# A change to a kernel

A Trainium2 kernel in raw Bass. Each change is traced through the code before it is run; then its result is given, and at the end why.

## The inputs

From the reference program:

~~~python
kernel_name = 'mk_xattn_seq_d4_seqx_r8_bd66a8'
~~~

The reference program's inputs, by name, type and shape:

~~~text
x: float32 [2, 256, 256]
ctx_2048: float32 [2, 512, 256]
mask_BxS2_ik0: int32 [2, 512]
mask_BxS2_bf1: bool [2, 512]
L0_xattn_q_w: float32 [256, 256]
L0_xattn_q_b: float32 [256]
L0_xattn_kv_w: float32 [256, 512]
L0_xattn_kv_b: float32 [512]
L0_xattn_out_w: float32 [256, 256]
L0_xattn_out_b: float32 [256]
L0_xattn_postnorm_w: float32 [256]
L0_xattn_mlp_w1: float32 [256, 1024]
L0_xattn_mlp_b1: float32 [1024]
L0_xattn_mlp_w2: float32 [1024, 256]
L0_xattn_mlp_b2: float32 [256]
L1_xattn_ln1_scale: float32 [256]
L1_xattn_ln1_offset: float32 [256]
L1_xattn_wq1: float32 [256, 2048]
L1_xattn_bq1: float32 [2048]
L1_xattn_wk1: float32 [256, 2048]
L1_xattn_bk1: float32 [2048]
L1_xattn_wv1: float32 [256, 2048]
L1_xattn_bv1: float32 [2048]
L1_xattn_wo1: float32 [2048, 256]
L1_xattn_bo1: float32 [256]
L1_xattn_bias_k1: float32 [1, 1, 16, 128]
L1_xattn_bias_v1: float32 [1, 1, 16, 128]
L1_xattn_ln2_scale: float32 [256]
L1_xattn_ln2_offset: float32 [256]
L1_xattn_wq2: float32 [256, 2048]
L1_xattn_bq2: float32 [2048]
L1_xattn_wk2: float32 [256, 2048]
L1_xattn_bk2: float32 [2048]
L1_xattn_wv2: float32 [256, 2048]
L1_xattn_bv2: float32 [2048]
L1_xattn_wo2: float32 [2048, 256]
L1_xattn_bo2: float32 [256]
L1_xattn_bias_k2: float32 [1, 1, 16, 128]
L1_xattn_bias_v2: float32 [1, 1, 16, 128]
L1_xattn_ln_mlp_scale: float32 [256]
L1_xattn_ln_mlp_offset: float32 [256]
L1_xattn_w_fc1: float32 [256, 1024]
L1_xattn_b_fc1: float32 [1024]
L1_xattn_w_fc2: float32 [1024, 256]
L1_xattn_b_fc2: float32 [256]
L2_xattn_Wq: float32 [256, 256]
L2_xattn_Wk: float32 [256, 256]
L2_xattn_Wv: float32 [256, 256]
L2_xattn_Wo: float32 [256, 256]
L2_xattn_ln_gamma: float32 [256]
L2_xattn_ln_beta: float32 [256]
L2_xattn_gate: float32 [1]
L3_xattn_ln1_w: float32 [256]
L3_xattn_ln1_b: float32 [256]
L3_xattn_q_w: float32 [256, 256]
L3_xattn_q_b: float32 [256]
L3_xattn_k_w: float32 [256, 256]
L3_xattn_k_b: float32 [256]
L3_xattn_v_w: float32 [256, 256]
L3_xattn_v_b: float32 [256]
L3_xattn_cproj_w: float32 [256, 256]
L3_xattn_cproj_b: float32 [256]
L3_xattn_ln2_w: float32 [256]
L3_xattn_ln2_b: float32 [256]
L3_xattn_fc_w: float32 [256, 1024]
L3_xattn_fc_b: float32 [1024]
L3_xattn_proj_w: float32 [1024, 256]
L3_xattn_proj_b: float32 [256]
~~~

## The kernel

This version passes the check below. Parts that the changes do not touch are left out, as marked.

~~~python
from contextlib import ExitStack
import numpy as np
from concourse import mybir
F32 = mybir.dt.float32
F32R = mybir.dt.float32r
I32 = mybir.dt.int32
U8 = mybir.dt.uint8
ALU = mybir.AluOpType
ACT = mybir.ActivationFunctionType
AX = mybir.AxisListType
P = 128
B = 2
Q = 256
S = 512
D = 256
KT = D // P
ROWS = B * Q
RT = ROWS // P
CT = B * S // P
H = 16
DN = D // H
DW = 128
F = 1024
FT = F // P
# ... lines 25 to 28 left out
def raw(ap):
    return ap.bitcast(F32)
class Ring:
    def __init__(self, banks, sem, name):
        self.banks = banks
        self.n = len(banks)
        self.full = sem(f"{name}_full")
        self.hi_done = sem(f"{name}_hi_done")
        self.free = [sem(f"{name}_free{i}") for i in range(self.n)]
# ... lines 38 to 55 left out
class Chain:
    def __init__(self, engine, done):
        self.engine, self.done, self.count = engine, done, 0
# ... lines 59 to 64 left out
        last = nc.vector.bn_stats(stats[:, t, :], rows[:, t, :])
# ... lines 66 to 68 left out
        last = nc.vector.bn_aggr(moments[:, t, :], stats[:, t, :])
# ... lines 70 to 76 left out
class Phase:
    def __init__(self, nc, name):
        self.nc, self.name, self.ctx, self.sems = nc, name, ExitStack(), []
    def __enter__(self):
        self.ctx.__enter__()
        return self
    def __exit__(self, *error):
        self.ctx.__exit__(*error)
        if self.sems and not error[0]:
            self.nc.clear_and_free_semaphores(self.sems)
            self.nc.all_engine_barrier()
    def sb(self, name, shape, dt=F32):
        return self.ctx.enter_context(self.nc.sbuf_tensor(f"{self.name}_{name}", shape, dt))
    def hilo(self, name, shape):
        return self.sb(name + "_hi", shape, F32R), self.sb(name + "_lo", shape, F32R)
    def psum(self, n):
        return [self.ctx.enter_context(self.nc.psum_tensor(f"{self.name}_bank{i}", [P, 512], F32)) for i in range(n)]
    def sem(self, name):
        self.sems.append(self.nc.alloc_semaphore(f"{self.name}_{name}"))
        return self.sems[-1]
    def ring(self, banks):
# ... lines 98 to 104 stand in the diff
        loaded, cleared, ident_ready = ph.sem("loaded"), ph.sem("cleared"), ph.sem("ident_ready")
        block = ph.block()
        jobs = [(keep["ctxT"], ctx_rows, kt, 4 * g) for kt in range(KT) for g in range(CT // 4)]
        jobs += [(keep["latT"], keep["x"], kt, 0) for kt in range(KT)]
        @block.sync
# ... lines 110 to 115 stand in the diff
            pool.wait_ge(cleared, 1)
            nc.gpsimd.affine_select(out=keep["ident"][:, :], in_=keep["ident"][:, :], compare_op=ALU.not_equal, fill=1.0,
                                    base=0, pattern=[[-1, P]], channel_multiplier=1).then_inc(ident_ready, 1)
        @block.tensor
        def _(pe):
            pe.wait_ge(loaded, 32)
            pe.wait_ge(ident_ready, 1)
            for job, (_, rows, kt, t0) in enumerate(jobs):
                ring.wait_bank(pe, job)
                for t in range(4):
                    last = nc.tensor.transpose(ring.bank(job)[:, t * P:(t + 1) * P],
                                               rows[:, t0 + t, kt * P:(kt + 1) * P], keep["ident"][:, :])
                last.then_inc(ring.full, 1)
        @block.scalar
        def _(act):
            for job, (to, _, kt, t0) in enumerate(jobs):
                act.wait_ge(ring.full, job + 1)
                nc.scalar.copy(to[0][:, kt, t0 * P:t0 * P + 512], ring.bank(job)[:, :]).then_inc(ring.hi_done, 1)
        @block.vector
        def _(dve):
            for job, (to, _, kt, t0) in enumerate(jobs):
                dve.wait_ge(ring.hi_done, job + 1)
                nc.vector.tensor_tensor(to[1][:, kt, t0 * P:t0 * P + 512], ring.bank(job)[:, :],
                                        raw(to[0][:, kt, t0 * P:t0 * P + 512]), ALU.subtract).then_inc(ring.freed_by(job), 1)
def narrow_attention(nc, io, keep, cfg):
    name, nk, queries, sources = cfg["name"], cfg["nk"], cfg["queries"], cfg["keys"]
# ... lines 142 to 146 left out
    with Phase(nc, name) as ph:
        w_qkv = ph.sb("w_qkv", [P, 2, 3, 512], F32R)
        w_out = ph.sb("w_out", [P, 2, 2, 512], F32R)
        bias = ph.sb("bias", [P, 8])
        out_bias = ph.sb("out_bias", [P, D])
        gate = ph.sb("gate", [P, 1])
# ... lines 153 to 167 left out
        stage = flat[:, 0:5 * 512].rearrange("p (i n) -> p i n", i=5)
        if cfg["bias_values"]:
# ... lines 170 to 176 left out
            wide_loaded, cols_loaded, spread_clear, spread_ready = ph.sem("wide_loaded"), ph.sem("cols_loaded"), ph.sem("spread_clear"), ph.sem("spread_ready")
# ... lines 178 to 184 left out
        scores = ph.ctx.enter_context(nc.psum_tensor(f"{name}_scores", [P, score_slots, slot_width], F32))
        ring = ph.ring(banks)
        q_dram = nc.dram_tensor(f"{name}_q_dram", [OCTETS, 8, DN, 3, Q], F32).ap()
        k_dram = nc.dram_tensor(f"{name}_k_dram", [OCTETS, 8, DN, 3, nk], F32).ap()
        Q_PARTS, K_PARTS = (0, 1, 0), (0, 0, 1)
        mask_dram = nc.dram_tensor(f"{name}_mask_dram", [1, B, nk], F32).ap()
        written = [ph.sem(f"written{o}") for o in range(OCTETS)]
        loaded, small_loaded = [ph.sem(f"loaded{i}") for i in range(5)], ph.sem("small_loaded")
        bias_loaded, mask_loaded, mask_written = ph.sem("bias_loaded"), ph.sem("mask_loaded"), ph.sem("mask_written")
        w_hi, w_lo = ph.sem("w_hi"), ph.sem("w_lo")
        zeroed, padding_set, mask_ready, gate_ready = ph.sem("zeroed"), ph.sem("padding_set"), ph.sem("mask_ready"), ph.sem("gate_ready")
        cleared = [ph.sem(f"cleared{i}") for i in range(2)]
        stack_loaded = [ph.sem(f"stack_loaded{i}") for i in range(2)]
        scores_full, max_done, exp_done = ph.sem("scores_full"), ph.sem("max_done"), ph.sem("exp_done")
# ... lines 199 to 204 stand in the diff
        key_jobs = {(mt, b): [("k", mt, b, c0, n) for c0, n in ([(0, S)] + ([(S, extra)] if extra else []))]
                    for mt in range(KT) for b in range(B)}
        front = ["rows"] * (KT if cfg["rows"] else 0) + key_jobs[0, 0] + [("q", 0)] + key_jobs[1, 0] + [("q", 1)] + \
                key_jobs[0, 1] + key_jobs[1, 1]
        parts = NormParts(ph, cfg["lnp"]) if cfg["rows"] else None
        v_jobs = [(b, 2 * i) for b in range(B) for i in range(nkt // 2)]
# ... lines 211 to 214 left out
        def key_source(part, kt, b, c0, n):
            src, per = (sources[0], S) if c0 < S else (sources[1], extra)
            at = b * per + (c0 if c0 < S else c0 - S)
            return src[part][:, kt, at:at + n]
        LAG = 3 if nk == S else 2
# ... lines 220 to 223 left out
        for t in range(HEADS):
            if product_before(t) is not None:
                order.append(("V", product_before(t), 0))
                if cfg["bias_values"] and product_before(t) == BIAS_UNIT:
                    order.append(("B", 0, 0))
            order += [("T", t, c) for c in range(tj)]
        order.append(("V", units - 1, 0))
        def slot_scores(m):
            return scores[:, m % score_slots, 0:nk]
        job_of = {what: u0 + i for i, what in enumerate(order)}
        o0 = u0 + len(order)
        by_act = lambda g, c: c % 2 == 0
        unit_copies = lambda unit: [job_of["T", 4 * unit + j, c] for j in range(4) for c in range(tj)]
# ... lines 237 to 243 stand in the diff
                if i == WEIGHTS[1]:
                    if parts:
                        parts.load(sp, io)
                if i == WEIGHTS[2]:
                    sp.dma_start(gate[:, :], io[cfg["gate"]].partition_broadcast(P)).then_inc(small_loaded, 16)
                    sp.dma_start(out_bias[:, :], io[cfg["out_bias"]].partition_broadcast(P)).then_inc(small_loaded, 16)
            if cfg["bias_values"]:
                for i in range(2):
                    sp.dma_start(wide_cols[:, i, :, :], io[f"L1_cols{i + 1}"]).then_inc(cols_loaded, 16)
            def write(o):
                b, kt = divmod(o, KT)
                ring.wait_evacuated(sp, front.index(key_jobs[kt, b][-1]))
                for c, part in enumerate(K_PARTS):
                    heads = k_dram[o, :, :, c, :].rearrange("h r n -> (h r) n")
                    sp.dma_start(heads, raw(kT[part][:, kt, b * nk:(b + 1) * nk])).then_inc(written[o], 16)
                if o == 0:
                    sp.wait_ge(mask_ready, 1)
                    sp.dma_start(mask_dram, raw(mask_row[:, :, :])).then_inc(mask_written, 16)
                ring.wait_evacuated(sp, front.index(("q", kt)))
                for c, part in enumerate(Q_PARTS):
                    heads = q_dram[o, :, :, c, :].rearrange("h r n -> (h r) n")
                    sp.dma_start(heads, raw(qT[part][:, kt, b * Q:(b + 1) * Q])).then_inc(written[o], 16)
            for o in range(OCTETS):
# ... lines 267 to 277 left out
                for a in range(2):
                    row = 64 * a + 48
                    sp.dma_start(raw(k_stack[r][row:row + 1, :, :]),
                                 mask_dram[0:1, b:b + 1, :].broadcast_to([1, 4, nk])).then_inc(stack_loaded[r], 16)
                sp.wait_ge(written[o], 96)
                for a in range(2):
                    rows = slice(64 * a, 64 * a + 48)
                    sp.dma_start(raw(k_stack[r][rows, :, :]), k_dram[o, a:8:2, :, :, :].rearrange("t r c n -> (r c) t n")).then_inc(stack_loaded[r], 16)
                    sp.dma_start(raw(q_stack[r][rows, a, :, :]), q_dram[o, a:8:2, :, :, :].rearrange("t r c n -> (r c) t n")).then_inc(stack_loaded[r], 16)
                if o == 1 and cfg["bias_values"]:
                    for other in range(2, OCTETS):
                        sp.wait_ge(written[other], 96)
                    sp.wait_ge(ring.full, u0)
                    rows = [io[f"L1_wo{i + 1}"].rearrange("(h p) n -> p h n", p=P) for i in range(2)]
                    for part, to in enumerate(wide_parts):
                        n0 = wide_at.index((part, 0))
                        for i in range(2):
# ... lines 295 to 300 stand in the diff
            if parts and not parts.plain:
                parts.root(nc, pool)
                pool.wait_ge(parts.rstd_ready, 1)
            if extra:
                nc.gpsimd.memset(raw(mask_row[:, :, S:nk]), 0.0).then_inc(padding_set, 1)
            pool.wait_ge(mask_ready, 1)
            for r in range(2):
                if r:
                    padding = v[:, :, :].rearrange("p t (h d) -> p t h d", d=32)[:, :, :, DN:32]
                    nc.gpsimd.memset(padding, 0.0).then_inc(padding_set, 1)
                    if cfg["bias_values"]:
                        nc.gpsimd.memset(spread[:, :, :, :], 0.0).then_inc(spread_clear, 1)
                nc.gpsimd.memset(raw(q_stack[r][:, :, :, :]), 0.0).then_inc(zeroed, 1)
                pool.wait_ge(zeroed, r + 1)
                for a in range(2):
                    nc.gpsimd.memset(raw(q_stack[r][64 * a + 32:64 * a + 64, a, :, :]), 1.0).then_inc(cleared[r], 1)
# ... lines 317 to 319 left out
                nc.gpsimd.memset(raw(k_stack[r][:, :, :]), 0.0).then_inc(cleared[r], 1)
# ... lines 321 to 326 left out
        def _(pe):
            for job, item in enumerate(front):
# ... lines 329 to 334 left out
                pe.wait_ge(w_lo, 2 if kind == "q" else 1)
                if kind == "q" and parts:
                    for back in range(KT):
                        ring.wait_evacuated(pe, parts.first + back)
# ... lines 339 to 346 left out
            for i, (b, t0) in enumerate(v_jobs):
                job = v0 + i
                pe.wait_ge(w_lo, 3)
# ... lines 350 to 414 left out
            pe.wait_ge(w_lo, 5)
# ... lines 416 to 428 left out
        def projected(item):
# ... lines 430 to 432 left out
            return [t[:, mt, b * nk + c0:b * nk + c0 + n] for t in kT], n, 2 + mt
        @block.scalar
        def _(act):
            load_table(nc, keep, ACT.Exp)
            if parts and parts.plain:
                parts.scale(nc, act, ring)
# ... lines 439 to 446 stand in the diff
                    continue
                out, n, column = projected(item)
                act.wait_ge(ring.full, job + 1)
# ... lines 450 to 457 stand in the diff
            act.wait_ge(padding_set, 2 if extra else 1)
            for i, (b, t0) in enumerate(v_jobs):
                job = v0 + i
                act.wait_ge(ring.full, job + 1)
                for t in range(2):
                    last = nc.scalar.copy(v[:, b * nkt + t0 + t, :].rearrange("p (h d) -> p h d", h=H)[:, :, 0:DN],
                                          ring.bank(job)[:, t * D:(t + 1) * D].rearrange("p (h d) -> p h d", h=H))
                last.then_inc(ring.freed_by(job), 1)
            def evacuate(t):
                if product_before(t) is not None:
                    high_v(product_before(t))
                    if cfg["bias_values"] and product_before(t) == BIAS_UNIT:
                        job = job_of["B", 0, 0]
                        act.wait_ge(ring.full, job + 1)
                        nc.scalar.copy(keep["bias_values"][:, :, :].rearrange("h i n -> h (i n)"),
# ... lines 473 to 479 left out
            def high_v(unit):
# ... lines 481 to 485 left out
                nc.scalar.activation(attended[0][:, quad, b * Q:(b + 1) * Q], ring.bank(job)[:, 0:Q], ACT.Identity,
                                     bias=bias[:, 4 + quad:5 + quad]).then_inc(ring.hi_done, 1)
            for g in range(HEADS + LAG):
                if g < HEADS:
                    for m in (2 * g, 2 * g + 1):
# ... lines 491 to 494 left out
                        nc.scalar.activation(probs[:, m % probs_slots, :], slot_scores(m), ACT.Exp,
                                             bias=neg_max[:, small:small + 1],
# ... lines 497 to 501 left out
        def _(dve):
            link = Chain(dve, dve_done)
            if parts:
                norm_link = Chain(dve, parts.dve_done)
                parts.normalise(nc, dve, norm_link, keep["x"], 1e-5, True)
                if parts.plain:
# ... lines 508 to 514 stand in the diff
                    nc.vector.tensor_scalar(bias[:, 0:2], bias[:, 0:2], cfg["scale"], None, ALU.mult).then_inc(bias_ready, 1)
                    dve.wait_ge(mask_loaded, 16)
                    if extra:
                        dve.wait_ge(padding_set, 1)
                    nc.vector.tensor_scalar(mask_row[0:1, :, 0:S], mask_raw[0:1, :].rearrange("o (b s) -> o b s", b=B), 0.0, MASKED,
                                            ALU.is_equal, ALU.mult).then_inc(mask_ready, 1)
                if n == 1 and parts and not parts.plain:
                    parts.split(nc, dve, norm_link, ring, queries)
            dve.wait_ge(bias_ready, 1)
            def low(job, nth, out, col, n):
                dve.wait_ge(ring.hi_done, nth + 1)
                nc.vector.scalar_tensor_tensor(out[1], ring.bank(job)[:, 0:n], bias[:, col:col + 1], raw(out[0]),
                                               ALU.add, ALU.subtract).then_inc(ring.freed_by(job), 1)
            for job, item in enumerate(front):
                if item == "rows":
                    continue
                out, n, column = projected(item)
# ... lines 532 to 538 stand in the diff
                for i in range(2):
                    for c in range(4):
                        last = nc.vector.tensor_tensor(spread[:, i, c:H:4, c], wide_cols[:, i, 3, c:H:4],
                                                       wide_cols[:, i, 2, c:H:4], ALU.subtract)
                last.then_inc(spread_ready, 1)
            def low_v(unit):
# ... lines 545 to 548 left out
                low(job_of["V", unit, 0], v0 + unit, [t[:, quad, b * Q:(b + 1) * Q] for t in attended], 4 + quad, Q)
# ... lines 550 to 577 left out
            dve.wait_ge(small_loaded, 32)
# ... lines 579 to 585 left out
            for t in range(RT):
                job = o0 + t
                rows = (keep["x"] if cfg["in_place"] else keep["sum"])[:, t, :]
                dve.wait_ge(ring.full, job + 1)
                nc.vector.scalar_tensor_tensor(rows, ring.bank(job)[:, 0:D], gate[:, 0:1] if cfg["gated"] else 1.0, rows,
                                               ALU.mult, ALU.add).then_inc(ring.freed_by(job), 1)
class NormParts:
    def __init__(self, ph, lnp, tiles=RT, first=0, tag="", place=None):
        sb = place or ph.sb
        self.lnp, self.tiles, self.first = lnp, tiles, first
        self.jobs = [(kt, 4 * g) for kt in range(KT) for g in range(tiles // 4)]
        self.plain = lnp is None
        if self.plain:
            self.whole = sb(tag + "whole", [P, KT, tiles * P])
            self.dve_done = ph.sem(tag + "norm_step")
            return
        self.normed = sb(tag + "normed", [P, tiles, D])
        self.whole = sb(tag + "whole", [P, KT, tiles * P])
        self.stats, self.moments = sb(tag + "stats", [P, tiles, 6]), sb(tag + "moments", [P, tiles, 2])
        self.shifted, self.power, self.rstd = sb(tag + "shifted", [P, tiles]), sb(tag + "power", [P, tiles]), sb(tag + "rstd", [P, tiles])
        self.scale_shift = sb(tag + "scale_shift", [P, 4])
        self.cols_loaded, self.power_set = ph.sem(tag + "cols_loaded"), ph.sem(tag + "power_set")
        self.shifted_ready, self.rstd_ready, self.normed_ready = ph.sem(tag + "shifted_ready"), ph.sem(tag + "rstd_ready"), ph.sem(tag + "normed_ready")
        self.dve_done = ph.sem(tag + "norm_step")
    def load(self, sp, io):
        if self.plain:
            return
        sp.dma_start(self.scale_shift[:, :], io[self.lnp]).then_inc(self.cols_loaded, 16)
# ... lines 614 to 620 left out
    def statistics(self, nc, link, rows, eps, centred):
        if self.plain:
            return
        row_statistics(nc, link, rows, self.tiles, self.stats, self.moments, self.shifted, eps,
                       centred).then_inc(self.shifted_ready, 1)
# ... lines 626 to 637 left out
    def transpose(self, nc, pe, ring, keep):
        if not self.plain:
            pe.wait_ge(self.normed_ready, 1)
        rows = keep["x"] if self.plain else self.normed
# ... lines 642 to 647 left out
    def scale(self, nc, act, ring):
        if not self.plain:
            act.wait_ge(self.cols_loaded, 16)
        for job, (kt, t0) in enumerate(self.jobs, self.first):
            act.wait_ge(ring.full, job + 1)
            if self.plain:
                nc.scalar.copy(self.whole[:, kt, t0 * P:t0 * P + 512], ring.bank(job)[:, :]).then_inc(ring.hi_done, 1)
                continue
            nc.scalar.activation(self.whole[:, kt, t0 * P:t0 * P + 512], ring.bank(job)[:, :], ACT.Identity,
                                 bias=self.scale_shift[:, 2 + kt:3 + kt],
                                 scale=self.scale_shift[:, kt:kt + 1]).then_inc(ring.hi_done, 1)
    def split(self, nc, dve, link, ring, out):
        for job, (kt, t0) in enumerate(self.jobs, self.first):
# ... lines 661 to 663 left out
            nc.vector.tensor_tensor(lo, whole, raw(hi), ALU.subtract).then_inc(ring.freed_by(job), 1)
def mlp(nc, io, keep, cfg):
    with Phase(nc, cfg["name"]) as ph:
        parts = NormParts(ph, cfg["lnp"])
        stage = ph.sb("stage", [P, 8, 512])
        w = ph.hilo("w", [P, 8, 512])
        b1 = ph.sb("b1", [P, FT])
        b2 = ph.sb("b2", [P, D])
        hT = ph.hilo("hT", [P, KT, ROWS])
        activated = ph.sb("activated", [P, 4, ROWS])
        hidden = ph.hilo("hidden", [P, FT, ROWS])
        fold = BiasKeyFold(ph) if cfg["fold"] else None
        if cfg["context"]:
            context = NormParts(ph, cfg["context_lnp"], CT, first=KT + FT, tag="context_")
            context_rows, context_loaded = ph.sb("context_rows", [P, CT, D]), ph.sem("context_loaded")
        ring = ph.ring(ph.psum(4))
        loaded = [ph.sem(f"loaded{i}") for i in range(4)]
        small_loaded, w_hi, w_lo = ph.sem("small_loaded"), ph.sem("w_hi"), ph.sem("w_lo")
# ... lines 682 to 685 left out
        rows = keep[cfg["rows"]]
        up0 = KT
        fold_job = up0 + FT
        down0 = up0 + FT + (len(context.jobs) if cfg["context"] else 0) + (1 if fold else 0)
        turn_job = down0 + RT - 1
        def down_job(t):
            return down0 + t + (1 if fold and t == RT - 1 else 0)
        @block.sync
        def _(sp):
            parts.load(sp, io)
            for i in range(4):
                sp.dma_start(stage[:, 2 * i:2 * i + 2, :], io[cfg["w"]][:, 2 * i:2 * i + 2, :]).then_inc(loaded[i], 16)
            sp.dma_start(b1[:, :], io[cfg["b1"]]).then_inc(small_loaded, 16)
            sp.dma_start(b2[:, :], io[cfg["b2"]].partition_broadcast(P)).then_inc(small_loaded, 16)
            if fold:
                fold.load_cols(sp, io)
                fold.load(sp, io)
# ... lines 703 to 708 stand in the diff
                    sp.dma_start(io["out"].rearrange("b (t p) d -> p (b t) d", p=P)[:, t, :], keep["x"][:, t, :]).then_inc(stored, 16)
                sp.wait_ge(stored, 16 * RT)
        @block.gpsimd
        def _(pool):
            if fold:
                nc.gpsimd.memset(fold.spread[:, :, :, :], 0.0).then_inc(fold.clear, 1)
            parts.root(nc, pool)
            if cfg["context"]:
                context.root(nc, pool)
        @block.tensor
        def _(pe):
            parts.transpose(nc, pe, ring, keep)
            for m in range(FT):
# ... lines 722 to 725 left out
                pe.wait_ge(w_lo, 4)
# ... lines 727 to 733 left out
            if fold:
                ring.wait_bank(pe, fold_job)
                fold.multiply(nc, pe, ring.bank(fold_job)).then_inc(ring.full, 1)
            pe.wait_ge(w_lo, 8)
            for t in range(RT):
                if fold and t == RT - 1:
                    ring.wait_evacuated(pe, fold_job)
                    ring.wait_bank(pe, turn_job)
                    fold.turn(nc, ring.bank(turn_job), keep["ident"][:, :]).then_inc(ring.full, 1)
# ... lines 743 to 751 left out
        def _(act):
            load_table(nc, keep, cfg["gelu"])
            for i in range(8):
                act.wait_ge(loaded[i // 2], 16)
                nc.scalar.copy(w[0][:, i, :], stage[:, i, :]).then_inc(w_hi, 1)
                if i == 3:
                    parts.scale(nc, act, ring)
            act.wait_ge(small_loaded, 32)
            for m in range(FT):
# ... lines 761 to 764 left out
                nc.scalar.activation(activated[:, m % 4, :], ring.bank(job)[:, :], cfg["gelu"],
                                     bias=b1[:, m:m + 1]).then_inc(ring.hi_done, 1)
            if cfg["context"]:
                context.scale(nc, act, ring)
            if fold:
                act.wait_ge(ring.full, fold_job + 1)
                nc.scalar.copy(fold.rows[:, :], ring.bank(fold_job)[:, :]).then_inc(ring.freed_by(fold_job), 1)
# ... lines 772 to 776 left out
        def _(dve):
            link = Chain(dve, parts.dve_done)
            parts.normalise(nc, dve, link, rows, cfg["eps"], cfg["centred"])
            for i in range(8):
                dve.wait_ge(w_hi, i + 1)
                nc.vector.tensor_tensor(w[1][:, i, :], stage[:, i, :], raw(w[0][:, i, :]), ALU.subtract).then_inc(w_lo, 1)
                if i == 3:
                    parts.split(nc, dve, link, ring, hT)
            dve.wait_ge(small_loaded, 32)
# ... lines 786 to 788 left out
            for m in range(FT):
# ... lines 790 to 792 left out
                nc.vector.tensor_tensor(hidden[1][:, m, :], activated[:, m % 4, :], raw(hidden[0][:, m, :]),
                                        ALU.subtract).then_inc(ring.freed_by(job), 1)
# ... lines 795 to 809 left out
class BiasKeyFold:
    def __init__(self, ph):
        self.wq = [ph.sb(f"fold_wq{i}", [P, H, D]) for i in range(2)]
        self.cols = [ph.sb(f"fold_cols{i}", [P, 4, H]) for i in range(2)]
        self.spread = ph.sb("fold_spread", [P, 2, H, 32])
        self.rows = ph.sb("fold_rows", [P, 2 * D])
        self.loaded = [ph.sem(f"fold_loaded{i}") for i in range(2)]
        self.cols_loaded, self.clear, self.ready = ph.sem("fold_cols_loaded"), ph.sem("fold_clear"), ph.sem("fold_ready")
    def load_cols(self, sp, io):
        for i in range(2):
            sp.dma_start(self.cols[i][:, :, :], io[f"L1_cols{i + 1}"]).then_inc(self.cols_loaded, 16)
    def load(self, sp, io):
        for i in range(2):
            sp.dma_start(self.wq[i][:, :, :], io[f"L1_wqT{i + 1}"]).then_inc(self.loaded[i], 16)
    def spread_keys(self, nc, dve):
        dve.wait_ge(self.cols_loaded, 32)
        dve.wait_ge(self.clear, 1)
        for i in range(2):
            for c in range(4):
                last = nc.vector.tensor_copy(self.spread[:, i, c:H:4, c], self.cols[i][:, 1, c:H:4])
        last.then_inc(self.ready, 1)
    def multiply(self, nc, pe, bank):
        pe.wait_ge(self.ready, 1)
        for i in range(2):
            pe.wait_ge(self.loaded[i], 16)
            for c in range(4):
                for j in range(4):
                    h = 4 * j + c
                    last = nc.tensor.matmul(bank[32 * j:32 * j + 32, i * D:(i + 1) * D], self.spread[:, i, h, :],
                                            self.wq[i][:, h, :], start=c == 0, stop=c == 3)
        return last
    def turn(self, nc, bank, ident):
# ... lines 842 to 848 stand in the diff
    UN = 2 * B
    GL = PAIRS * UN
    SK = S // P
    scale = float(DW) ** -0.5
    QS = [("q", 0), ("q", 1)]
    KV = [("k", 0, 0), ("k", 0, 1), ("k", 1, 0), ("k", 1, 1)] + [("v", t) for t in range(0, CT, 2)]
    PROJ = QS + KV
    def share(p, u):
        if p == PAIRS:
            return KV[2 * u:2 * u + 2]
        if p == PAIRS + 1:
# ... lines 860 to 866 stand in the diff
        k = [ph.hilo(f"k{j}", [P, 2, B * S]) for j in range(2)]
        v = [ph.hilo(f"v{j}", [P, CT, 2 * DW]) for j in range(2)]
        cols = [ph.sb(f"cols{i}", [P, 4, H]) for i in range(LAYERS)]
        bk = [ph.sb(f"bk{i}", [P, H]) for i in range(LAYERS)]
        out_bias = [ph.sb(f"out_bias{i}", [P, D]) for i in range(LAYERS)]
        bias_product = [ph.sb(f"bias_product{i}", [P, H]) for i in range(LAYERS)]
        probs = ph.sb("probs", [P, 2, 2, S])
        probsT = [ph.hilo(f"probsT{j}", [P, 2 * SK * P]) for j in range(2)]
        attended = [ph.hilo(f"attended{j}", [P, Q]) for j in range(2)]
# ... lines 876 to 914 left out
        parts = [NormParts(ph, f"L1_ln{i + 1}p", first=job_of["norm0", i], tag=f"of{i}_",
                           place=lambda what, shape: norm_place(what[4:], shape)) for i in range(LAYERS)]
        parts[1].scale_shift = ph.sb("scale_shift_again", [P, 4])
        ones = ph.sb("ones", [P, P])
        banks = ph.psum(4)
        scores = ph.ctx.enter_context(nc.psum_tensor(f"{name}_scores", [P, 2, S], F32))
        sums = ph.ctx.enter_context(nc.psum_tensor(f"{name}_sums", [P, RT, D], F32))
        ring = ph.ring(banks)
        loaded, small_loaded = [ph.sem(f"loaded{j}") for j in range(2)], ph.sem("small_loaded")
        pool_done, w_ready, wo_ready = ph.sem("pool_done"), ph.sem("w_ready"), ph.sem("wo_ready")
# ... lines 925 to 931 stand in the diff
        def unit(g):
            p, u = divmod(g, UN)
# ... lines 934 to 948 stand in the diff
                if p >= 2:
                    sp.wait_ge(wo_ready, p - 1)
                sp.dma_start(stage[p % 2][:, :], io[f"L1_w{p // PAIRS + 1}"][p % PAIRS]).then_inc(loaded[p % 2], 16)
        @block.gpsimd
        def _(pool):
# ... lines 954 to 958 left out
            for p in range(ALL):
                j = p % 2
                if p:
                    pool.wait_ge(loaded[j], 16 * (p // 2 + p % 2))
                    link(nc.gpsimd.tensor_scalar(stage[j][:, 0:512], stage[j][:, 0:512], scale, 1.0, ALU.mult, ALU.mult))
# ... lines 964 to 966 left out
                    nc.gpsimd.tensor_tensor(w[j][1][:, :], stage[j][:, 0:1536], raw(w[j][0][:, :]),
                                            ALU.subtract).then_inc(w_ready, 1)
                else:
                    pool.wait_ge(first_loaded[3], 16)
# ... lines 971 to 976 left out
                nc.gpsimd.tensor_tensor(wo[j][1][:, :, :].rearrange("p h n -> p (h n)"), part,
                                        raw(wo[j][0][:, :, :]).rearrange("p h n -> p (h n)"), ALU.subtract).then_inc(wo_ready, 1)
        @block.tensor
        def _(pe):
# ... lines 981 to 1044 left out
            def bias_products(layer):
                ring.wait_evacuated(pe, job_of["bias", layer])
                for t in range(RT):
                    last = nc.tensor.matmul(sums[:, t, :], bias_probsT[:, t * P:(t + 1) * P], keep["bias_values"][:, layer, :],
                                            start=False, stop=True, skip_group_check=True)
                last.then_inc(sums_full, 1)
            def queries(layer):
# ... lines 1052 to 1060 left out
                pe.wait_ge(cols_scaled, LAYERS)
# ... lines 1062 to 1119 left out
        def _(act):
            load_table(nc, keep, ACT.Exp)
            def high(job, out, column, n=512):
                act.wait_ge(ring.full, job + 1)
                source = ring.bank(job)[:, 0:n]
                if column is None:
                    nc.scalar.copy(out, source).then_inc(ring.hi_done, 1)
                else:
                    nc.scalar.activation(out, source, ACT.Identity, bias=column).then_inc(ring.hi_done, 1)
            for c in FIRST_ORDER[:3]:
                act.wait_ge(first_loaded[c], 16)
                nc.scalar.mul(w[0][0][:, c * 512:(c + 1) * 512], stage[0][:, c * 512:(c + 1) * 512],
                              1.0 if c else scale).then_inc(first_hi, 1)
                if c == FIRST_ORDER[0]:
                    parts[0].scale(nc, act, ring)
            act.wait_ge(small_loaded, 48 * LAYERS)
            for layer in range(LAYERS):
# ... lines 1137 to 1142 left out
                act.wait_ge(cols_scaled, LAYERS)
# ... lines 1144 to 1147 left out
                nc.scalar.mul(keep["bias_scores"][:, :, :].rearrange("p t h -> p (t h)"), ring.bank(job)[:, 0:RT * H],
                              scale).then_inc(ring.hi_done, 1)
                for gl in range(GL + 1):
# ... lines 1151 to 1163 left out
                    else:
                        job = job_of["bias", layer]
                        act.wait_ge(ring.full, job + 1)
                        nc.scalar.copy(bias_probsT[:, :], ring.bank(job)[:, :]).then_inc(ring.freed_by(job), 1)
# ... lines 1168 to 1171 left out
        def _(dve):
            link = Chain(dve, dve_done)
            highs = [0]
            def low(job, out, column, n=512):
                highs[0] += 1
                dve.wait_ge(ring.hi_done, highs[0])
                source = ring.bank(job)[:, 0:n]
                if column is None:
                    nc.vector.tensor_tensor(out[1], source, raw(out[0]), ALU.subtract).then_inc(ring.freed_by(job), 1)
                else:
                    nc.vector.scalar_tensor_tensor(out[1], source, column, raw(out[0]), ALU.add,
                                                   ALU.subtract).then_inc(ring.freed_by(job), 1)
            def low_weights(n, c):
                dve.wait_ge(first_hi, n)
                part = np.s_[:, c * 512:(c + 1) * 512]
                nc.vector.scalar_tensor_tensor(w[0][1][part], stage[0][part], 1.0 if c else scale, raw(w[0][0][part]),
                                               ALU.mult, ALU.subtract).then_inc(first_lo, 1)
            def split_norm(layer):
                norm = parts[layer]
                for job, (kt, t0) in enumerate(norm.jobs, norm.first):
# ... lines 1192 to 1195 left out
                    nc.vector.tensor_tensor(lo, whole, raw(hi), ALU.subtract).then_inc(ring.freed_by(job), 1)
            for layer in range(LAYERS):
# ... lines 1198 to 1205 left out
                if layer == 0:
# ... lines 1207 to 1210 left out
                    dve.wait_ge(small_loaded, 48 * LAYERS)
# ... lines 1212 to 1214 left out
                    for i in range(LAYERS):
                        nc.vector.tensor_scalar(cols[i][:, 0, :], cols[i][:, 0, :], scale, None, ALU.mult).then_inc(cols_scaled, 1)
# ... lines 1217 to 1222 left out
                dve.wait_ge(cols_scaled, LAYERS)
# ... lines 1224 to 1231 left out
                for gl in range(GL + 1):
# ... lines 1233 to 1261 left out
                    if gl:
                        j, hh, b, h = unit(g - 1)
                        low(job_of["V", g - 1], both(attended[(g - 1) % 2], np.s_[:, :]), cols[layer][:, 2, h:h + 1], Q)
            dve.wait_ge(sums_full, LAYERS)
            for t in range(RT):
                nc.vector.tensor_tensor(keep["x"][:, t, :], sums[:, t, :], keep["x"][:, t, :], ALU.add)
def program(nc, io):
    with ExitStack() as ctx:
        def sb(name, shape, dt=F32):
            return ctx.enter_context(nc.sbuf_tensor(name, shape, dt))
        keep = {"x": sb("x_rows", [P, RT, D]), "sum": sb("sum_rows", [P, RT, D]), "ident": sb("ident", [P, P]), "nowhere": sb("nowhere", [P, 1]),
                "bias_scores": sb("bias_scores", [P, RT, H]), "neg_bias_scores": sb("neg_bias_scores", [P, RT, H]),
                "bias_values": sb("bias_values", [P, 2, D]), "folded": sb("folded", [P, 2, KT, H])}
        for name, n in (("ctxT", B * S), ("latT", ROWS)):
            keep[name + "_at"] = nc.sbuf_base
# ... lines 1277 to 1301 stand in the diff
    a = {name: np.asarray(value) for name, value in inputs.items()}
    def tiles(w):
        return w.reshape(-1, P, w.shape[1]).transpose(1, 0, 2)
    def columns(vector):
        return vector.reshape(-1, P).T
    def padded_heads(w):
        out = np.zeros((H, 32, w.shape[1]), w.dtype)
        out[:, 0:DN] = w.reshape(H, DN, -1)
# ... lines 1310 to 1333 left out
    for out, names in (("L0", ("mlp_w1", "mlp_b1", "mlp_w2", "mlp_b2")), ("L1", ("w_fc1", "b_fc1", "w_fc2", "b_fc2")),
                       ("L3", ("fc_w", "fc_b", "proj_w", "proj_b"))):
        w1, b1, w2, b2 = (a[f"{out}_xattn_{n}"] for n in names)
# ... lines 1337 to 1349 left out
    arrays, io = {}, {}
    for name, value in t.items():
        arrays[f"in_{name}"] = np.ascontiguousarray(value)
        io[name] = nc.dram_tensor(f"in_{name}", value.shape, mybir.dt.from_np(value.dtype), kind="ExternalInput").ap()
    io["out"] = nc.dram_tensor("out_x", (B, Q, D), F32, kind="ExternalOutput").ap()
# ... lines 1355 to 1357 left out
~~~

## The check

Each version is built for the chip and then run in the instruction-level simulator with its race detector on. The run must end, and the outputs must be finite and agree with the reference within bounds. A version can fail by a data race, a semaphore race, a deadlock, NaN or inf, wrong values, a read of memory that it has not written, or a refusal by the build. The simulator fills memory that was never written with NaN and refuses most reads of bytes that still belong to an earlier tile. The race detector takes semaphore waits and drains, with what follows from them, as order. Queue order serves between TensorE's matmuls and transposes, except in the row-tile case below; on another engine it does not order a compute instruction's write after an earlier compute instruction's read, whatever the distance. It also counts as data races, when nothing orders them, two engines on one PSUM bank and 32-partition quadrant, reads included; two matmuls from different row tiles of one tiling mode into one bank and quadrant; and two Pool instructions in which different Q7 cores both read or both write the same 16 partitions, the cores being counted from each operand's start partition. A wait on an engine's compute instruction covers its earlier compute instructions. Most reads of SBUF or PSUM bytes last written under another tensor's name are refused, padding included.

## Change 1, to the kernel above

~~~diff
--- before.py
+++ after.py
@@ -98,7 +98,17 @@
         return Ring(banks, self.sem, "ring")
     def block(self):
         return self.ctx.enter_context(self.nc.Block())
-def transpose_context(nc, io, keep):
+class Ahead:
+    def __init__(self, nc, mem, name, source, pieces):
+        self.source, self.pieces = source, pieces
+        self.stage = mem.enter_context(nc.sbuf_tensor(f"{name}_ahead", [P, len(pieces), 512], F32))
+        self.loaded = {i: nc.alloc_semaphore(f"{name}_ahead_loaded{i}") for i in pieces}
+    def load(self, sp):
+        for i in self.pieces:
+            sp.dma_start(self.piece(i), self.source[:, i, :]).then_inc(self.loaded[i], 16)
+    def piece(self, i):
+        return self.stage[:, sorted(self.pieces).index(i), :]
+def transpose_context(nc, io, keep, then):
     with Phase(nc, "prep") as ph:
         ctx_rows = ph.sb("ctx_rows", [P, CT, D])
         ring = ph.ring(ph.psum(4))
@@ -110,6 +120,7 @@
         def _(sp):
             sp.dma_start(ctx_rows[:, :, :], io["ctx_2048"].rearrange("b (t p) d -> p (b t) d", p=P)).then_inc(loaded, 16)
             sp.dma_start(keep["x"][:, :, :], io["x"].rearrange("b (t p) d -> p (b t) d", p=P)).then_inc(loaded, 16)
+            then.load(sp)
         @block.gpsimd
         def _(pool):
             nc.gpsimd.memset(keep["ident"][:, :], 0.0).then_inc(cleared, 1)
@@ -199,6 +210,11 @@
         inverse_done, normed, dve_done, bias_ready = ph.sem("inverse_done"), ph.sem("normed"), ph.sem("dve_done"), ph.sem("bias_ready")
         block = ph.block()
         WEIGHTS = (1, 0, 2, 3, 4)
+        ahead = cfg["ahead"]
+        def raw_weight(i):
+            return ahead.piece(i) if i in ahead.pieces else stage[:, i, :]
+        def weight_loaded(i):
+            return ahead.loaded[i] if i in ahead.pieces else loaded[i]
         w = [[w_qkv[:, part, i, :] if i < 3 else w_out[:, part, i - 3, :] for i in range(5)] for part in range(2)]
         wq, wk, wv = ([w[part][i].rearrange("p (k n) -> p k n", k=KT) for part in range(2)] for i in range(3))
         wo = [w_out[:, part, :, :].rearrange("p s (g n) -> p (s g) n", g=2) for part in range(2)]
@@ -237,7 +253,8 @@
         @block.sync
         def _(sp):
             for i in WEIGHTS:
-                sp.dma_start(stage[:, i, :], io[cfg["w"]][:, i, :]).then_inc(loaded[i], 16)
+                if i not in ahead.pieces:
+                    sp.dma_start(stage[:, i, :], io[cfg["w"]][:, i, :]).then_inc(loaded[i], 16)
                 if i == WEIGHTS[0]:
                     sp.dma_start(bias[:, :], io[cfg["bias"]]).then_inc(bias_loaded, 16)
                     sp.dma_start(mask_raw[:, :], io[cfg["mask"]]).then_inc(mask_loaded, 16)
@@ -295,6 +312,8 @@
                             h0, h1 = max(n0 - i * H, 0), min(n0 + to.shape[1] - i * H, H)
                             if h0 < h1:
                                 sp.dma_start(to[:, h0 + i * H - n0:h1 + i * H - n0, :], rows[i][:, h0:h1, :]).then_inc(wide_loaded, 16)
+            if cfg["then"]:
+                cfg["then"].load(sp)
         stack_dmas = 6
         @block.gpsimd
         def _(pool):
@@ -439,8 +458,8 @@
             for n, i in enumerate(WEIGHTS[:3]):
                 if parts and not parts.plain and n == 2:
                     parts.scale(nc, act, ring)
-                act.wait_ge(loaded[i], 16)
-                nc.scalar.mul(w[0][i], stage[:, i, :], 1.0 if i else cfg["scale"]).then_inc(w_hi, 1)
+                act.wait_ge(weight_loaded(i), 16)
+                nc.scalar.mul(w[0][i], raw_weight(i), 1.0 if i else cfg["scale"]).then_inc(w_hi, 1)
             act.wait_ge(bias_ready, 1)
             for job, item in enumerate(front):
                 if item == "rows":
@@ -450,8 +469,8 @@
                 nc.scalar.activation(out[0], ring.bank(job)[:, 0:n], ACT.Identity,
                                      bias=bias[:, column:column + 1]).then_inc(ring.hi_done, 1)
             for i in WEIGHTS[3:]:
-                act.wait_ge(loaded[i], 16)
-                nc.scalar.copy(w[0][i], stage[:, i, :]).then_inc(w_hi, 1)
+                act.wait_ge(weight_loaded(i), 16)
+                nc.scalar.copy(w[0][i], raw_weight(i)).then_inc(w_hi, 1)
             act.wait_ge(small_loaded, 32)
             if cfg["gated"]:
                 nc.scalar.activation(gate[:, :], gate[:, :], ACT.Tanh).then_inc(gate_ready, 1)
@@ -508,7 +527,7 @@
                     parts.split(nc, dve, norm_link, ring, queries)
             for n, i in enumerate(WEIGHTS[:3]):
                 dve.wait_ge(w_hi, n + 1)
-                nc.vector.scalar_tensor_tensor(w[1][i], stage[:, i, :], 1.0 if i else cfg["scale"], raw(w[0][i]),
+                nc.vector.scalar_tensor_tensor(w[1][i], raw_weight(i), 1.0 if i else cfg["scale"], raw(w[0][i]),
                                                ALU.mult, ALU.subtract).then_inc(w_lo, 1)
                 if n == 0:
                     dve.wait_ge(bias_loaded, 16)
@@ -532,7 +551,7 @@
                 low(job, job, out, column, n)
             for n, i in enumerate(WEIGHTS[3:], 3):
                 dve.wait_ge(w_hi, n + 1)
-                nc.vector.tensor_tensor(w[1][i], stage[:, i, :], raw(w[0][i]), ALU.subtract).then_inc(w_lo, 1)
+                nc.vector.tensor_tensor(w[1][i], raw_weight(i), raw(w[0][i]), ALU.subtract).then_inc(w_lo, 1)
             if cfg["bias_values"]:
                 dve.wait_ge(cols_loaded, 32)
                 dve.wait_ge(spread_clear, 1)
@@ -703,6 +722,8 @@
             if cfg["context"]:
                 context.load(sp, io)
                 sp.dma_start(context_rows[:, :, :], io["ctx_2048"].rearrange("b (t p) d -> p (b t) d", p=P)).then_inc(context_loaded, 16)
+            if cfg["then"]:
+                cfg["then"].load(sp)
             if cfg["out"] is not None:
                 for t in range(RT):
                     ring.wait_evacuated(sp, down_job(t))
@@ -842,7 +863,7 @@
         for x in range(2 * KT):
             last = nc.tensor.transpose(bank[:, x * P:(x + 1) * P], self.rows[:, x * P:(x + 1) * P], ident)
         return last
-def wide_attentions(nc, io, keep):
+def wide_attentions(nc, io, keep, ahead):
     name = "L1a"
     LAYERS = 2
     ALL = LAYERS * PAIRS
@@ -860,7 +881,7 @@
             return QS[u:u + 1]
         return (PROJ[0:3], PROJ[3:6], PROJ[6:8], PROJ[8:10])[u] if p < ALL else []
     with Phase(nc, name) as ph:
-        stage = [ph.sb(f"stage{j}", [P, 2048]) for j in range(2)]
+        stage = [ahead.stage[:, :, :].rearrange("p c n -> p (c n)"), ph.sb("stage1", [P, 2048])]
         w = [ph.hilo(f"w{j}", [P, 1536]) for j in range(2)]
         wo = [ph.hilo(f"wo{j}", [P, 2, D]) for j in range(2)]
         q = [ph.hilo(f"q{j}", [P, 2, ROWS]) for j in range(2)]
@@ -925,7 +946,7 @@
         cols_scaled, out_done, scores_full = ph.sem("cols_scaled"), ph.sem("out_done"), ph.sem("scores_full")
         max_done, exp_done, normed, dve_done = ph.sem("max_done"), ph.sem("exp_done"), ph.sem("normed"), ph.sem("dve_done")
         sums_full, sums_free = ph.sem("sums_full"), ph.sem("sums_free")
-        first_loaded = [ph.sem(f"first_loaded{c}") for c in range(4)]
+        first_loaded = ahead.loaded
         first_hi, first_lo, ones_set = ph.sem("first_hi"), ph.sem("first_lo"), ph.sem("ones_set")
         block = ph.block()
         FIRST_ORDER = (1, 2, 0, 3)
@@ -934,15 +955,11 @@
             return p % 2, u // B, u % B, 2 * (p % PAIRS) + u // B
         @block.sync
         def _(sp):
-            for c in FIRST_ORDER:
-                sp.dma_start(stage[0][:, c * 512:(c + 1) * 512],
-                             io["L1_w1"][0][:, c * 512:(c + 1) * 512]).then_inc(first_loaded[c], 16)
-                if c == 1:
-                    for i in range(LAYERS):
-                        parts[i].load(sp, io)
-                        sp.dma_start(cols[i][:, :, :], io[f"L1_cols{i + 1}"]).then_inc(small_loaded, 16)
-                        sp.dma_start(bk[i][:, :], io[f"L1_bk{i + 1}"]).then_inc(small_loaded, 16)
-                        sp.dma_start(out_bias[i][:, :], io[f"L1_bo{i + 1}"].partition_broadcast(P)).then_inc(small_loaded, 16)
+            for i in range(LAYERS):
+                parts[i].load(sp, io)
+                sp.dma_start(cols[i][:, :, :], io[f"L1_cols{i + 1}"]).then_inc(small_loaded, 16)
+                sp.dma_start(bk[i][:, :], io[f"L1_bk{i + 1}"]).then_inc(small_loaded, 16)
+                sp.dma_start(out_bias[i][:, :], io[f"L1_bo{i + 1}"].partition_broadcast(P)).then_inc(small_loaded, 16)
             for p in range(1, ALL):
                 if p == 2:
                     sp.wait_ge(first_lo, 3)
@@ -1277,25 +1294,35 @@
             keep[name] = sb(name + "_hi", [P, KT, n], F32R), sb(name + "_lo", [P, KT, n], F32R)
         keep["stored"] = ctx.enter_context(nc.semaphore("stored"))
         keep["hT"] = keep["latT"]
-        transpose_context(nc, io, keep)
-        narrow_attention(nc, io, keep, dict(
-            name="L0a", nk=S + Q, nan_if_masked=False, queries=keep["latT"], keys=[keep["ctxT"], keep["latT"]], mask="mask_ik0", mask_dtype=I32,
-            w="L0_w", bias="L0_bias", out_bias="L0_bo", gate="L2_gate", gated=False, scale=1.0 / DN, in_place=False, bias_values=True, rows=False, lnp=None))
-        mlp(nc, io, keep, dict(name="L0m", rows="sum", lnp="L0_lnp", eps=1e-6, centred=False, w="L0_wm", b1="L0_b1", b2="L0_b2",
-                               gelu=ACT.Gelu_apprx_tanh, out=None, fold=True, context=None))
-        wide_attentions(nc, io, keep)
-        with Phase(nc, "L2") as ph:
-            audT = ph.hilo("audT", [P, KT, B * S])
-            mlp(nc, io, keep, dict(name="L1m", rows="x", lnp="L1_lnmp", eps=1e-5, centred=True, w="L1_wm", b1="L1_b1", b2="L1_b2",
-                                   gelu=ACT.Gelu, out=None, fold=False, context=audT, context_lnp="L2_lnp"))
+        with ExitStack() as mem:
+            ahead = Ahead(nc, mem, "L0a", io["L0_w"], (1, 0))
+            transpose_context(nc, io, keep, ahead)
             narrow_attention(nc, io, keep, dict(
-                name="L2a", nk=S, nan_if_masked=True, rows=True, lnp=None, queries=keep["hT"], keys=[audT], mask="mask_bf1", mask_dtype=U8,
-                w="L2_w", bias="L2_bias", out_bias="L2_bo", gate="L2_gate", gated=True, scale=DN ** -0.5, in_place=True, bias_values=False))
-        narrow_attention(nc, io, keep, dict(
-            name="L3a", nk=S, nan_if_masked=False, rows=True, lnp="L3_ln1p", queries=keep["hT"], keys=[keep["ctxT"]], mask="mask_bf1", mask_dtype=U8,
-            w="L3_w", bias="L3_bias", out_bias="L3_bo", gate="L2_gate", gated=False, scale=DN ** -0.5, in_place=True, bias_values=False))
+                ahead=ahead, then=None,
+                name="L0a", nk=S + Q, nan_if_masked=False, queries=keep["latT"], keys=[keep["ctxT"], keep["latT"]], mask="mask_ik0", mask_dtype=I32,
+                w="L0_w", bias="L0_bias", out_bias="L0_bo", gate="L2_gate", gated=False, scale=1.0 / DN, in_place=False, bias_values=True, rows=False, lnp=None))
+        with ExitStack() as mem:
+            ahead = Ahead(nc, mem, "L1a", io["L1_w1"][0].rearrange("p (c n) -> p c n", c=4), (1, 2, 0, 3))
+            mlp(nc, io, keep, dict(name="L0m", rows="sum", lnp="L0_lnp", eps=1e-6, centred=False, w="L0_wm", b1="L0_b1", b2="L0_b2",
+                                   gelu=ACT.Gelu_apprx_tanh, out=None, fold=True, context=None, then=ahead))
+            wide_attentions(nc, io, keep, ahead)
+        with ExitStack() as mem:
+            ahead = Ahead(nc, mem, "L3a", io["L3_w"], (1, 0, 2))
+            with Phase(nc, "L2") as ph:
+                first = Ahead(nc, ph.ctx, "L2a", io["L2_w"], (1, 0, 2))
+                audT = ph.hilo("audT", [P, KT, B * S])
+                mlp(nc, io, keep, dict(name="L1m", rows="x", lnp="L1_lnmp", eps=1e-5, centred=True, w="L1_wm", b1="L1_b1", b2="L1_b2",
+                                       gelu=ACT.Gelu, out=None, fold=False, context=audT, context_lnp="L2_lnp", then=first))
+                narrow_attention(nc, io, keep, dict(
+                    ahead=first, then=ahead,
+                    name="L2a", nk=S, nan_if_masked=True, rows=True, lnp=None, queries=keep["hT"], keys=[audT], mask="mask_bf1", mask_dtype=U8,
+                    w="L2_w", bias="L2_bias", out_bias="L2_bo", gate="L2_gate", gated=True, scale=DN ** -0.5, in_place=True, bias_values=False))
+            narrow_attention(nc, io, keep, dict(
+                ahead=ahead, then=None,
+                name="L3a", nk=S, nan_if_masked=False, rows=True, lnp="L3_ln1p", queries=keep["hT"], keys=[keep["ctxT"]], mask="mask_bf1", mask_dtype=U8,
+                w="L3_w", bias="L3_bias", out_bias="L3_bo", gate="L2_gate", gated=False, scale=DN ** -0.5, in_place=True, bias_values=False))
         mlp(nc, io, keep, dict(name="L3m", rows="x", lnp="L3_ln2p", eps=1e-5, centred=True, w="L3_wm", b1="L3_b1", b2="L3_b2",
-                               gelu=ACT.Gelu_apprx_tanh, out="out", fold=False, context=None))
+                               gelu=ACT.Gelu_apprx_tanh, out="out", fold=False, context=None, then=None))
 def kernel(**inputs):
     import concourse.bacc as bacc
     from concourse.bass_utils import run_bass_kernel_spmd as run
~~~

### Trace

1. The diff, hunk by hunk.
- `Ahead` is new: an SBUF stage `[P, len(pieces), 512]`, one semaphore per piece, `load` and `piece`.
- `transpose_context` gains `then` and ends its sync stream with `then.load(sp)`.
- `narrow_attention` gains `raw_weight(i)` and `weight_loaded(i)`. Its sync loop skips the pieces in `ahead.pieces`, and `cfg["then"].load(sp)` comes at the end of its sync stream.
- The ACT and DVE weight lines of `narrow_attention` read `raw_weight(i)`; ACT waits on `weight_loaded(i)`.
- `mlp` loads `cfg["then"]` after the context load.
- `wide_attentions` takes `ahead`. `stage[0]` becomes a flattened view of `ahead.stage`, `first_loaded` becomes `ahead.loaded`, and the four first loads leave its sync stream.
- `program` scopes each `Ahead` in an `ExitStack` or in the "L2" phase.

2. Does `piece` match load to read? For L0a, `(1, 0)` gives sorted `[0, 1]`, so piece 1 is slot 1 and piece 0 is slot 0. For L2a and L3a, `(1, 0, 2)` gives slots 0, 1, 2. For L1a, `(1, 2, 0, 3)` gives slot c for c = 0..3. `load` writes through the same `piece(i)`, so the slot written and the slot read agree whatever the order of issue. `loaded` is a dict keyed by piece number, and `first_loaded[c]` and `first_loaded[3]` index it by the same c.

3. L0a weights, first trips. SP in "prep" issues pieces 1 and 0, each adding 16 to its own semaphore. In L0a, ACT takes i=1 with `act.wait_ge(weight_loaded(i), 16)`, reads slot 1 and increments `w_hi` to 1; then i=0 takes `w_hi` to 2. For i=2, 3, 4, not in `pieces`, it waits on `loaded[i]` and reads `stage[:, i, :]`, which SP still loads. DVE waits `w_hi` n+1 and reads the same `raw_weight(i)`; ACT's wait precedes that increment, so DVE is ordered after the DMA. The DMA page of the Trainium skill says a full 16 means all data has landed, and that DMAs in flight sharing one semaphore are the danger; here each piece owns its semaphore. Closed.

4. Did skipping the DMA drop the small loads? The `if i not in ahead.pieces` guards only the `dma_start`; `if i == WEIGHTS[0]` and its siblings remain at loop level. So bias, mask, gate and `out_bias` still load, and `small_loaded` still reaches 32. `loaded[0]` and `loaded[1]` are never incremented in L0a. The printed waits all go through `weight_loaded`, which does not select them. Closed on printed lines.

5. Can the phase end wipe an in-flight semaphore? `__exit__` clears `self.sems`, filled only by `Phase.sem`. `Ahead` uses `nc.alloc_semaphore` directly, so its counts survive "prep", L0m, L1m and L2a. Those semaphores are never cleared or reused, and each reaches 16 once. There are 2+4+3+3 = 12 of them beside one phase's set. No clear races with a wait.

6. Is the destination free when a preload lands? L0a's stage is entered before "prep" and outlives it. L1a's stage reuses addresses after L0a's phase exit with `all_engine_barrier()`; its DMA is issued in L0m, after that barrier. L2a's `first` sits in the "L2" phase, above `ahead` for L3a; both stay allocated while L1m and L2a run, so neither phase's tensors overlap them. "L2" has no semaphores and so no barrier of its own, but the inner L2a phase has one before "L2" releases memory. L3m can reuse L3a's stage only after L3a's barrier. Closed.

7. The wide first pair. ACT waits `first_loaded[c]` for c = 1, 2, 0, reads `stage[0][:, c*512:(c+1)*512]` and adds to `first_hi`; `low_weights` follows with `dve.wait_ge(first_hi, n)`. Pool waits `first_loaded[3]` for the `wo` part. The view `p c n -> p (c n)` is contiguous, so column c*512 is slot c. Source: `io["L1_w1"][0]` is 2048 wide, split into four of 512, as the removed lines did.

8. Does the p=2 load overwrite unread bytes? SP does `sp.wait_ge(first_lo, 3)` and `sp.wait_ge(wo_ready, 1)` before writing `stage[0]`. The first covers slots 0..2 after both ACT and DVE; the second covers Pool's reads of slot 3. Both also follow the preload's completion, so write-after-write is ordered too. For p=2 Pool waits `loaded[0]` at 16*(1+0) = 16, one increment; for p=1 it waits `loaded[1]` at 16. The removed loads used `first_loaded`, so these counts do not change.

9. What else left with the removed block? The `parts[i].load`, `cols`, `bk` and `out_bias` DMAs were kept; `small_loaded` gets 3*16 per layer, 96 in all, meeting `48 * LAYERS`. No wait was removed.

10. Names and missing keys: all three `mlp` calls carry `then`, all three `narrow_attention` calls carry `ahead` and `then`. `None` is tested before `.load`. Every operand is F32 SBUF read by ACT, DVE or Pool, or a plain DMA from SP; all legal.

11. Space. L1a moves 8 KiB out of the phase without growth. L0m gains 8 KiB: about 35 KiB of `keep`, 144 of its printed tensors and 8 give about 187 KiB, against the roughly 208 that the SBUF page of the Trainium skill gives as usable. L1m: 35 + 16 for `audT` + 12 + about 129 is about 192 KiB. L0a grows by 4 KiB, L2a by 12 and L3a by 6; their totals rest on left-out lines and cannot be formed. That leaves a small build risk.

12. Could `then.load` stall or be stalled? In L2a it follows the SP stream's ordinary waits, and nothing in L2a waits on it. L3a waits only after its block begins. In L0m it follows no printed wait. No cycle arises.

13. Weighing: no printed line yields a race, a stale count or a lost load. The riskiest new access is the wide stage's overwrite at p=2 of bytes preloaded a phase earlier, closed by `sp.wait_ge(first_lo, 3)` with `sp.wait_ge(wo_ready, p - 1)`. The unformed space totals are the remaining doubt. A pass is expected.

Verdict before the run: it passes the check (chance of passing: 85 in 100).

### Result

The version passed the check. It also gave the right result on a Trainium2 chip.

## Why change 1 passed

A near version failed with a data race:

~~~text
RaceCondition: Single-core race (core 0)
READ(L1a_ahead) without proper synchronization with prior op WRITE(L1a_ahead) that updates L1a_ahead_loaded2 to 16, but this READ only waited on L1a_ahead_loaded2 >= 0 since its last clear or decrement (38 increments before that are not counted). The prior op is SDMA packets on HWDGE queue of SP (qSPDynamicHW) engines 0,1,2,3,4,5,6,7,8,9,10,11,12,13,14,15 (#77 on engine 0).
[cut]
~~~

From that version to this one:

~~~diff
--- before.py
+++ after.py
@@ -105,8 +105,8 @@
         self.loaded = {i: nc.alloc_semaphore(f"{name}_ahead_loaded{i}") for i in pieces}
     def load(self, sp):
-        for n, i in enumerate(self.pieces):
-            sp.dma_start(self.stage[:, n, :], self.source[:, i, :]).then_inc(self.loaded[i], 16)
+        for i in self.pieces:
+            sp.dma_start(self.piece(i), self.source[:, i, :]).then_inc(self.loaded[i], 16)
     def piece(self, i):
-        return self.stage[:, self.pieces.index(i), :]
+        return self.stage[:, sorted(self.pieces).index(i), :]
 def transpose_context(nc, io, keep, then):
     with Phase(nc, "prep") as ph:
~~~

The easiest break is the wide attention's flattened view of the preload. `stage[0]` is `ahead.stage[:, :, :].rearrange("p c n -> p (c n)")`, and ACT reads `stage[0][:, c * 512:(c + 1) * 512]` after `act.wait_ge(first_loaded[c], 16)`. That read bypasses `piece`, so it needs piece c in slot c. `return self.stage[:, sorted(self.pieces).index(i), :]`, with `load` writing through `self.piece(i)`, gives that although the pieces are issued as `(1, 2, 0, 3)`.

The near version wrote `self.stage[:, n, :]` in issue order: piece 1 in slot 0, piece 2 in slot 1, piece 0 in slot 2, piece 3 in slot 3. ACT's first read, c = 1, waits on `loaded[1]` but touches slot 1, written under `loaded[2]`. The message names a write that updates `L1a_ahead_loaded2` to 16 and a READ that had waited on it only to 0. It does not name the reader; ACT's c = 1 read is likely. That the slot also held the wrong weights follows from the code; not run to values.

`narrow_attention` goes through `raw_weight(i)`, so both versions agree with themselves there. The deciding rule, from the message: a read must be ordered after its bytes' own write, as by a wait on the semaphore that this write increments, its own or one that precedes another engine's increment it waits for. The DMA page of the Trainium skill agrees: only the full 16 means all data landed.

The trace in hindsight. Step 2 decided it, with step 7: `sorted` puts L1a's piece c in slot c, and the wide view reads slot c under `first_loaded[c]`. The near version failed in exactly that match.

Recounted: 2+4+3+3 = 12 semaphores, 96 for `small_loaded`, 16 for the `loaded[j]` waits at p = 1 and p = 2, and about 187 and 192 KiB for L0m and L1m.

Steps 4, 8 and 11 leaned in part on left-out lines: other uses of `loaded`, Pool's reads of slot 3, and the unformed space totals. The pass settles that the build found room and that the simulator met no race or stall there; the separate chip run gave the right result.

To carry over. When preloads are issued in a different order from their indices and a later phase reads the buffer through a flattened view, check that each slot's bytes were written by the DMA whose semaphore that reader waits on.
